# Tensor-engine issue order in the first half-step of each attention layer, and the sync engine's DMA order between the whT stores and the first pair's loads

A Trainium2 kernel in raw Bass, reviewed for correctness before it was run.

## The reference

~~~python
import numpy as np
import jax
import jax.numpy as jnp
def _softmax(x, axis=-1):
    return jax.nn.softmax(x, axis=axis)
def _gelu(x):
    return jax.nn.gelu(x, approximate=True)
def _silu(x):
    return jax.nn.silu(x)
def _sigmoid(x):
    return jax.nn.sigmoid(x)
def _layernorm(x, axis=-1, eps=1e-05):
    m = jnp.mean(x, axis=axis, keepdims=True)
    v = jnp.var(x, axis=axis, keepdims=True)
    return (x - m) / jnp.sqrt(v + eps)
def _scatter_add(tgt, idx, src, axis=0):
    return tgt.at[idx].add(src)
def _segment_sum(src, seg, n):
    return jax.ops.segment_sum(src, seg, n)
kernel_name = 'mk_adj_preln_d2_adj_r2_3d5ef0'
def setup_inputs(seed: int=0):
    np.random.seed(seed)
    _w = jnp.asarray
    def _rec_inputs():
        import jax
        import jax.numpy as jnp
        _gk = jax.random.key(seed)
        x = -0.0005963 + 1.001 * jax.random.normal(jax.random.fold_in(_gk, 1), (3327, 256), jnp.float32)
        _a = jax.random.bernoulli(jax.random.fold_in(_gk, 2), 0.00240457, (3327, 3327))
        _af = _a.astype(jnp.float32)
        adj = _af
        return (x, adj)
    x, adj = _rec_inputs()
    def _L0_gnn_setup():
        import jax, jax.numpy as jnp
        import numpy as np
        N = 3072
        D_IN = 256
        D_OUT = 256
        DENSITY = 0.005
        key = jax.random.key(seed)
        ks = jax.random.split(key, 12)
        x = jax.random.normal(ks[0], (N, D_IN), dtype=jnp.float32)
        adj_a = (jax.random.uniform(ks[1], (N, N)) < DENSITY).astype(jnp.float32)
        adj_b = (jax.random.uniform(ks[2], (N, N)) < DENSITY).astype(jnp.float32)
        W_sa = jax.random.normal(ks[3], (D_IN, D_OUT), dtype=jnp.float32) * (1.414 / np.sqrt(D_IN + D_OUT))
        a_sa = jax.random.normal(ks[4], (1, 2 * D_OUT), dtype=jnp.float32) * (1.414 / np.sqrt(1 + 2 * D_OUT))
        stdv = 1.0 / np.sqrt(D_OUT)
        W_gcnb = jax.random.uniform(ks[5], (D_IN, D_OUT), minval=-stdv, maxval=stdv, dtype=jnp.float32)
        b_gcnb = jax.random.uniform(ks[6], (D_OUT,), minval=-stdv, maxval=stdv, dtype=jnp.float32)
        s = 1.0 / np.sqrt(2 * D_IN)
        Wa = jax.random.uniform(ks[7], (1, 2 * D_IN), minval=-s, maxval=s, dtype=jnp.float32)
        ba = jax.random.uniform(ks[8], (1,), minval=-s, maxval=s, dtype=jnp.float32)
        Wb = jax.random.uniform(ks[9], (1, 2 * D_IN), minval=-s, maxval=s, dtype=jnp.float32)
        bb = jax.random.uniform(ks[10], (1,), minval=-s, maxval=s, dtype=jnp.float32)
        return {'x': x, 'adj_a': adj_a, 'adj_b': adj_b, 'W_sa': W_sa, 'a_sa': a_sa, 'W_gcnb': W_gcnb, 'b_gcnb': b_gcnb, 'Wa': Wa, 'ba': ba, 'Wb': Wb, 'bb': bb}
    _L0_gnn_all = _L0_gnn_setup()
    _L0_gnn_in = {k: v for k, v in _L0_gnn_all.items() if k in ('W_sa', 'a_sa', 'W_gcnb', 'b_gcnb', 'Wa', 'ba', 'Wb', 'bb')}
    del _L0_gnn_all
    def _L1_gnn_setup():
        import jax, jax.numpy as jnp
        import numpy as np
        N = 4096
        D = 256
        L = 2
        NEG_SLOPE = 0.01
        def _gat_layer(x, W, adj):
            proj = x @ W
            Wh, Ws = jnp.split(proj, 2, axis=-1)
            scores = Wh @ Ws.T
            a = jax.nn.softmax(scores, axis=-1) * adj
            out = a @ Wh
            out = out + x
            return jax.nn.leaky_relu(out, NEG_SLOPE)
        key = jax.random.key(seed)
        k1, k2, k3 = jax.random.split(key, 3)
        inputs = jax.random.normal(k1, (N, D), dtype=jnp.float32)
        adj = jax.random.randint(k2, (N, N), 0, 2).astype(jnp.float32)
        W_stack = jax.random.normal(k3, (L, D, 2 * D), dtype=jnp.float32) * (1.0 / np.sqrt(D))
        return {'inputs': inputs, 'adj': adj, 'W_stack': W_stack}
    _L1_gnn_all = _L1_gnn_setup()
    _L1_gnn_in = {k: v for k, v in _L1_gnn_all.items() if k in ('W_stack',)}
    del _L1_gnn_all
    return {'x': x, 'adj': adj, 'L0_gnn_W_sa': _L0_gnn_in['W_sa'], 'L0_gnn_a_sa': _L0_gnn_in['a_sa'], 'L0_gnn_W_gcnb': _L0_gnn_in['W_gcnb'], 'L0_gnn_b_gcnb': _L0_gnn_in['b_gcnb'], 'L0_gnn_Wa': _L0_gnn_in['Wa'], 'L0_gnn_ba': _L0_gnn_in['ba'], 'L0_gnn_Wb': _L0_gnn_in['Wb'], 'L0_gnn_bb': _L0_gnn_in['bb'], 'L1_gnn_W_stack': _L1_gnn_in['W_stack']}
def reference(x, adj, L0_gnn_W_sa, L0_gnn_a_sa, L0_gnn_W_gcnb, L0_gnn_b_gcnb, L0_gnn_Wa, L0_gnn_ba, L0_gnn_Wb, L0_gnn_bb, L1_gnn_W_stack):
    import jax
    import jax.numpy as jnp
    def _L0_gnn_ref(x, adj_a, adj_b, W_sa, a_sa, W_gcnb, b_gcnb, Wa, ba, Wb, bb):
        import jax, jax.numpy as jnp
        import numpy as np
        N = 3072
        D_IN = 256
        D_OUT = 256
        DENSITY = 0.005
        type_sum_a = adj_a @ x
        type_sum_b = adj_b @ x
        attn_a = jax.nn.sigmoid(jnp.concatenate([type_sum_a, x], axis=1) @ Wa.T + ba)
        attn_b = jax.nn.sigmoid(jnp.concatenate([type_sum_b, x], axis=1) @ Wb.T + bb)
        h = x @ W_sa
        Hd = h.shape[1]
        s_left = h @ a_sa[0, :Hd]
        s_right = h @ a_sa[0, Hd:]
        scores = s_left[:, None] + s_right[None, :]
        e = jnp.where(adj_a != 0, jnp.exp(-jax.nn.leaky_relu(scores, 0.01)), 0.0)
        attn = e / (jnp.sum(e, axis=1, keepdims=True) + 1e-05)
        x_a = attn @ h
        x_b = adj_b @ (x @ W_gcnb) + b_gcnb
        return jax.nn.sigmoid(attn_a * x_a + attn_b * x_b)
    def _L1_gnn_ref(inputs, adj, W_stack):
        import jax, jax.numpy as jnp
        import numpy as np
        N = 4096
        D = 256
        L = 2
        NEG_SLOPE = 0.01
        def _gat_layer(x, W, adj):
            proj = x @ W
            Wh, Ws = jnp.split(proj, 2, axis=-1)
            scores = Wh @ Ws.T
            a = jax.nn.softmax(scores, axis=-1) * adj
            out = a @ Wh
            out = out + x
            return jax.nn.leaky_relu(out, NEG_SLOPE)
        x = inputs
        for l in range(W_stack.shape[0]):
            x = _gat_layer(x, W_stack[l], adj)
        return x
    h = jnp.maximum(_layernorm(x, axis=-1), 0.0)
    x = x + _L0_gnn_ref(h, adj, adj, L0_gnn_W_sa, L0_gnn_a_sa, L0_gnn_W_gcnb, L0_gnn_b_gcnb, L0_gnn_Wa, L0_gnn_ba, L0_gnn_Wb, L0_gnn_bb)
    h = jnp.maximum(_layernorm(x, axis=-1), 0.0)
    x = x + _L1_gnn_ref(h, adj, L1_gnn_W_stack)
    return x
_drawn_inputs = setup_inputs
def setup_inputs(seed=0):
    import zlib
    import numpy as np
    out = dict(_drawn_inputs(seed))
    spreads = {}
    factors = {'L0_gnn_a_sa': 8.0, 'L0_gnn_b_gcnb': 8.0, 'L0_gnn_Wa': 4.345, 'L1_gnn_W_stack': 3.669}
    for name, (base, spread) in spreads.items():
        noise = np.random.default_rng([zlib.crc32(name.encode()), seed]).standard_normal(out[name].shape)
        drawn = base * np.exp(spread * noise) if base else spread * noise
        out[name] = jnp.asarray(drawn.astype(out[name].dtype))
    for name, factor in factors.items():
        out[name] = (out[name] * factor).astype(out[name].dtype)
    return out
~~~

## The kernel before

This version passed the check below.

Parts that the change does not touch are left out, as marked.

~~~python
from contextlib import ExitStack
import concourse.bass as bass
from concourse import mybir
F32 = mybir.dt.float32
F32R = mybir.dt.float32r
U8 = mybir.dt.uint8
ALU = mybir.AluOpType
ACT = mybir.ActivationFunctionType
AX = mybir.AxisListType.X
P = 128
N = 3327
T = (N + P - 1) // P
NP = T * P
D = 256
K = D // P
PAIRS = T // 2
LAYERS = 2
SLOPE = 0.01
EPS_LN = 1e-5
EPS_DEN = 1e-5
GX = D + 2
HX = D + 4
WC = GX + HX + 2
X_PARTS = [(0, 8), (8, 16), (16, 22), (22, T)]
UNITS = T // 2
PART_J = [(0, 16), (16, T)]
C = 512
CHUNKS = (N + C - 1) // C
WIDTH = [C] * (CHUNKS - 1) + [NP - C * (CHUNKS - 1)]
REAL = [C] * (CHUNKS - 1) + [N - C * (CHUNKS - 1)]
BODY = 2 * CHUNKS
BACK = [(0, 7), (7, PAIRS), (PAIRS, PAIRS + 7), (PAIRS + 7, T)]
LEAD = 14
def ring(slots, last=()):
    def build(steps):
        whole = (steps - len(last)) if last else steps
        return [i % slots for i in range(whole)] + list(last)
    return build
def before(slots, i):
    n = len(slots)
    j = i - 1
    while slots[j % n] != slots[i]:
        j -= 1
    return j
STAGE = ring(6, [3])(UNITS)
WORK1 = ring(5)(UNITS)
HALF1 = ring(3, [1])(UNITS)
SBANK = ring(5)(BODY)
TBANK = ring(2)(BODY)
WORK2 = ring(5)(BODY)
HALF2 = ring(3)(BODY)
ORDER = "S0 W5 T0 S1 W6 T1 S2 S3 T2 W0 S4 T3 W1 S5 T4 W2 S6 T5 W3 T6 W4".split()
ORDER0 = "S0 S1 S2 S3 T0 T1 T2 W0 S4 T3 W1 S5 T4 W2 S6 T5 W3 T6 W4".split()
EVACUATE = {0: (1,), 1: (2, 3), 2: (4,), 3: (5,), 4: (6,)}
def two_graph_blocks(nc, xt, adjt, wx, rows, wst, out):
    ctx = ExitStack()
    with ctx:
        def sb(name, shape, dt):
            return ctx.enter_context(nc.sbuf_tensor(name, shape, dt))
        def sem(name):
            return ctx.enter_context(nc.semaphore(name))
        adj8_d = nc.dram_tensor("adj8_scratch", [PAIRS, P, T, 2 * P], U8).ap()
        whT_d = nc.dram_tensor("whT_scratch", [T, P, 2 * K * P], F32).ap()
        x1_d = nc.dram_tensor("x1_scratch", [T, P, D], F32).ap()
        X = sb("X", [P, T, D], F32)
        RA = sb("RA", [P, T, 516], F32R)
        RB = sb("RB", [P, T * 516], F32R)
        G = RB[:, :].rearrange("p (t c) -> p t c", t=T)
        WsT = RB[:, 0:2 * K * NP].rearrange("p (s k n) -> p s k n", s=2, k=K)
        ROW = sb("ROW", [P, 2, NP], F32)
        SLB = ROW[:, 0, :]
        STG = ROW[:, 1, 0:6 * C].rearrange("p (s c) -> p s c", s=6)
        WRAW0 = ROW[:, 1, 0:2 * WC].rearrange("p (k c) -> p k c", k=K)
        AROW = ROW[:, 1, 2 * WC:2 * WC + 2 * D]
        WRAW1 = ROW[:, 0, 0:K * 2 * D].rearrange("p (k c) -> p k c", k=K)
        AF = sb("AF", [P, 5, C], F32)
        HN = AF[:, 4, :].rearrange("p (h c) -> p h c", h=2)
        FR = sb("FR", [P, 9, C], F32R)
        AH, AL, RR = 0, 3, 6
        HT = [FR[:, 2 * b:2 * b + 2, :].rearrange("p s (k n) -> p s k n", k=K) for b in range(2)]
        WHS = [FR[:, 4 + 2 * b:6 + 2 * b, :].rearrange("p h (s d n) -> p h s d n", s=2, d=K) for b in range(2)]
        WSL = FR[:, 8, :].rearrange("p (s k c) -> p s k c", s=2, k=K)
        A8 = sb("A8", [P, T, 2 * P], U8)
        WX = sb("WX", [P, 2, K, WC], F32R)
        PEB = sb("PEB", [P, 2, GX], F32)
        PAB = sb("PAB", [P, 2, GX], F32)
        BIAS = sb("BIAS", [P, GX], F32)
        IDN = sb("IDN", [P, P], F32)
        MV = sb("MV", [P, T, 2], F32)
        BN = sb("BN", [P, 2, 6], F32)
        LNT = sb("LNT", [P, 6, T], F32)
        RSTD, NMR = LNT[:, 4, :], LNT[:, 5, :]
        XA = sb("XA", [P, T, 2], F32)
        SR = sb("SR", [P, T], F32)
        COL = sb("COL", [P, 48], F32)
        WV = COL[:, 0:4].rearrange("p (s k) -> p s k", s=2)
        ZZ = COL[:, 4:8].rearrange("p (h c) -> p h c", h=2)
        SG = COL[:, 8:12].rearrange("p (h c) -> p h c", h=2)
        DN = COL[:, 12:14]
        CA = COL[:, 14:16]
        MX = COL[:, 16:16 + CHUNKS]
        SM = COL[:, 24:40].rearrange("p (h c) -> p h c", h=2)
        NMX = COL[:, 40:42]
        DEN = COL[:, 42:43]
        RIN = COL[:, 43:44]
        AG = COL[:, 44:48].rearrange("p (h c) -> p h c", h=2)
        PS = ctx.enter_context(nc.psum_tensor("PS", [P, 8, C], F32))
        x_in = [sem(f"x_in{i}") for i in range(len(X_PARTS))]
        w_in = sem("w_in")
        const_in = sem("const_in")
        ident0 = sem("ident0")
        ident = sem("ident")
        stat0 = sem("stat0")
        stat = sem("stat")
        stat2 = sem("stat2")
        stat3 = sem("stat3")
        wv_step = sem("wv_step")
        w_ready = sem("w_ready")
        ln_in = sem("ln_in")
        ln_sqrt = sem("ln_sqrt")
        ln_step = sem("ln_step")
        ln_done = sem("ln_done")
        ones_set = sem("ones_set")
        hn_done = sem("hn_done")
        tp_done = sem("tp_done")
        hthi_done = sem("hthi_done")
        htlo_done = sem("htlo_done")
        sl_mm = sem("sl_mm")
        g_mm = sem("g_mm")
        h2_mm = sem("h2_mm")
        slb_done = sem("slb_done")
        ghi_done = sem("ghi_done")
        glo_done = sem("glo_done")
        h2hi_done = sem("h2hi_done")
        h2lo_done = sem("h2lo_done")
        stage_full = [sem(f"stage_full{i}") for i in range(6)]
        s_done = sem("s_done")
        bytes_out = [sem(f"bytes_out{i}") for i in range(6)]
        lr_done = sem("lr_done")
        e_done = sem("e_done")
        masked = sem("masked")
        adjr_done = sem("adjr_done")
        hi_done = sem("hi_done")
        lo_done = sem("lo_done")
        mm_done = sem("mm_done")
        first_done = sem("first_done")
        e_copied = sem("e_copied")
        a_copied = sem("a_copied")
# ... lines 149 to 168 left out
        wh_mm = sem("wh_mm")
        wshi_done = sem("wshi_done")
        wslo_done = sem("wslo_done")
        wthi_done = sem("wthi_done")
        wtlo_done = sem("wtlo_done")
        whhi_done = sem("whhi_done")
        whlo_done = sem("whlo_done")
        whT_last = sem("whT_last")
        whT_stored = [sem(f"whT_stored{b}") for b in range(2)]
        whT_full = [sem(f"whT_full{i}") for i in range(2)]
        adj8_full = [sem(f"adj8_full{i}") for i in range(2)]
        pad_zero = sem("pad_zero")
        sc_done = sem("sc_done")
        ev_done = sem("ev_done")
        max_done = sem("max_done")
        p_done = sem("p_done")
        t_done = sem("t_done")
        m_done = sem("m_done")
        ahi_done = sem("ahi_done")
        alo_done = sem("alo_done")
        av_done = sem("av_done")
        sum_step = sem("sum_step")
        rin_done = sem("rin_done")
        right_done = sem("right_done")
        o_read = sem("o_read")
        res_done = sem("res_done")
        x1_back = [sem(f"x1_back{i}") for i in range(len(BACK))]
        early_out = sem("early_out")
        late_out = sem("late_out")
        out_stored = sem("out_stored")
        block = ctx.enter_context(nc.Block())
        stage_uses = [STAGE.count(s) for s in range(6)]
        def staged(pr, u):
            return pr * (16 * stage_uses[STAGE[u]]) + 16 * (STAGE[:u].count(STAGE[u]) + 1)
        @block.sync
        def _(sp):
            for b in range(2):
                sp.sem_inc(whT_stored[b], 16)
            sp.dma_start(BIAS[:, :], rows[:, 2 * D:2 * D + GX]).then_inc(const_in, 16)
            sp.dma_start(AROW, rows[:, 0:2 * D]).then_inc(w_in, 16)
            sp.dma_start(WRAW0[:, :, 0:GX + D + 2], wx).then_inc(w_in, 16)
            for i, (t0, t1) in enumerate(X_PARTS):
                sp.dma_start(X[:, t0:t1, :], xt[:, t0:t1, :]).then_inc(x_in[i], 16)
            sp.wait_ge(w_ready, 2)
            def load_unit(pr, u, first):
                b, n = before(STAGE, u), STAGE[:u].count(STAGE[u])
                if not (first and n == 0):
                    read = sp.to_reg(pr * UNITS + (LEAD + b + 1))
                    stored = sp.to_reg(pr * (16 * stage_uses[STAGE[u]]) + 16 * n)
                    sp.wait_ge(w_ready, 2)
                    sp.wait_ge(adjr_done, read)
                    sp.wait_ge(masked, read)
                    sp.wait_ge(bytes_out[STAGE[u]], stored)
                sp.dma_start(STG[:, STAGE[u], :],
                             adjt[bass.ds(pr, 1), :, 2 * u:2 * u + 2, :].rearrange("o p j i -> p (o j i)"))\
                    .then_inc(stage_full[STAGE[u]], 16)
            for u in range(UNITS):
                load_unit(0, u, True)
            with sp.Fori(1, PAIRS) as pr:
                for u in range(UNITS):
                    load_unit(pr, u, False)
            sp.wait_ge(s_done, PAIRS * UNITS)
            for i in range(6):
                sp.wait_ge(bytes_out[i], 16 * PAIRS * stage_uses[i])
            def load_pair(layer, pr):
                for h in range(2):
                    reached = sp.to_reg(layer * (PAIRS * BODY) + pr * BODY + (LEAD + CHUNKS * (h - 1)))
                    sp.wait_ge(w_ready, 2)
                    sp.wait_ge(sc_done, reached)
                    sp.dma_start(FR[:, RR + h, :].bitcast(F32),
                                 whT_d[bass.ds(2 * pr + h, 1), :, :].rearrange("o p f -> p (o f)"))\
                      .then_inc(whT_full[h], 16)
                for g, (j0, j1) in enumerate(PART_J):
                    reached = sp.to_reg(layer * (PAIRS * BODY) + pr * BODY
                                        + (LEAD - CHUNKS + (j1 * P + C - 1) // C))
                    sp.wait_ge(w_ready, 2)
                    sp.wait_ge(m_done, reached)
                    sp.dma_start(A8[:, j0:j1, :],
                                 adj8_d[bass.ds(pr, 1), :, j0:j1, :].rearrange("o p j i -> p (o j) i"))\
                      .then_inc(adj8_full[g], 16)
            def store_whT(layer, pr, b, stored):
                reached = sp.to_reg(layer * PAIRS + pr + (1 + LEAD))
                sp.wait_ge(w_ready, 2)
                sp.wait_ge(wtlo_done, reached)
                sp.dma_start(whT_d[bass.ds(2 * pr, 2), :, :].rearrange("t p f -> p t f"),
                             FR[:, 4 + 2 * b:6 + 2 * b, :].bitcast(F32)).then_inc(stored, 16)
            with sp.Fori(0, LAYERS) as layer:
                reached = sp.to_reg(layer * (PAIRS * BODY) + (LEAD - CHUNKS))
                sp.wait_ge(w_ready, 2)
                sp.wait_ge(t_done, reached)
                sp.dma_start(WRAW1, wst[bass.ds(layer, 1), :, :, :].rearrange("o p k c -> p (o k) c"))\
                  .then_inc(w1_in, 16)
                with sp.Fori(0, (PAIRS - 1) // 2) as half:
                    for j in range(2):
                        store_whT(layer, half * 2 + j, j, whT_stored[j])
                store_whT(layer, PAIRS - 1, 0, whT_last)
                for b in range(2):
                    reached = sp.to_reg(layer * (8 * (PAIRS - 1)) + (8 * (PAIRS - 1) + 16))
                    sp.wait_ge(w_ready, 2)
                    sp.wait_ge(whT_stored[b], reached)
                load_pair(layer, 0)
                reached = sp.to_reg(layer * 16 + 16)
                sp.wait_ge(w_ready, 2)
                sp.wait_ge(whT_last, reached)
                with sp.Fori(1, PAIRS) as pr:
                    load_pair(layer, pr)
            back = ROW[:, :, :].rearrange("p h (t d) -> p (h t) d", d=D)
            for i, (t0, t1) in enumerate(BACK):
                chunks = -(-t1 * D // C) if t1 <= PAIRS else CHUNKS + -(-(t1 - PAIRS) * D // C)
                sp.wait_ge(t_done, LEAD + LAYERS * PAIRS * BODY - BODY + chunks)
                sp.dma_start(back[:, t0:t1, :], x1_d[t0:t1, :, :].rearrange("t p d -> p t d"))\
                  .then_inc(x1_back[i], 16)
            full = T - 1
            for i, (t0, t1) in enumerate(BACK):
                t1 = min(t1, full)
                sp.wait_ge((early_out, late_out)[i // 2], i % 2 + 1)
                sp.dma_start(out[t0 * P:t1 * P, :].rearrange("(t p) d -> p t d", p=P), X[:, t0:t1, :])\
                  .then_inc(out_stored, 16)
            sp.dma_start(out[full * P:N, :], X[0:N - full * P, full, :]).then_inc(out_stored, 16)
            sp.wait_ge(out_stored, 16 * len(BACK) + 16)
            sp.wait_ge(x1_stored, 16 * PAIRS)
        @block.gpsimd
        def _(pool):
            pool.sem_inc(alo_done, LEAD)
            nc.gpsimd.memset(IDN[:, :], 0.0).then_inc(ident0, 1)
            nc.gpsimd.memset(RA[:, :, D:D + 1].bitcast(F32), 1.0).then_inc(ones_set, 1)
            nc.gpsimd.memset(RA[:, :, D + 1:D + 2].bitcast(F32), 0.0).then_inc(ones_set, 1)
            pool.wait_ge(ident0, 1)
            nc.gpsimd.affine_select(out=IDN[:, :], in_=IDN[:, :], compare_op=ALU.not_equal, fill=1.0,
                                    base=0, pattern=[[-1, P]], channel_multiplier=1).then_inc(ident, 1)
            with pool.Fori(0, PAIRS) as pr:
                for u in range(UNITS):
                    s = WORK1[u]
                    reached = pool.to_reg(pr * UNITS + (LEAD + before(WORK1, u) + 1))
                    left = pool.to_reg(pr + (1 + LEAD))
                    pool.wait_ge(ident, 1)
                    if u == 0:
                        pool.wait_ge(slb_done, left)
                    if u == 4:
                        pool.wait_ge(tp_done, PAIRS + LEAD)
                    pool.wait_ge(h2lo_done, 2 * u + (2 + LEAD))
                    pool.wait_ge(lo_done, reached)
                    nc.gpsimd.tensor_tensor(
                        AF[:, s, :].rearrange("p (j i) -> p j i", j=2),
                        SLB[:, bass.ds(pr * 256, 256)].unsqueeze(1).broadcast_to([P, 2, 256]),
                        SR[:, 2 * u:2 * u + 2].unsqueeze(2).broadcast_to([P, 2, 256]),
                        ALU.add).then_inc(s_done, 1)
                    landed = pool.to_reg(staged(pr, u))
                    pool.wait_ge(ident, 1)
                    pool.wait_ge(stage_full[STAGE[u]], landed)
                    pool.wait_ge(ident, 1)
                    pool.dma_start(adj8_d[bass.ds(pr, 1), :, 2 * u:2 * u + 2, :].rearrange("o p j i -> p (o j i)"),
                                   STG[:, STAGE[u], :]).then_inc(bytes_out[STAGE[u]], 16)
            pool.wait_ge(lo_done, PAIRS * UNITS + LEAD)
            with pool.Fori(0, LAYERS) as layer:
                with pool.Fori(0, PAIRS) as pr:
                    pool.wait_ge(x_ready, layer * T + pr * 2 + 2)
                    pool.wait_ge(tp1_done, layer * PAIRS + pr + LEAD)
                    reached = pool.to_reg(layer * (PAIRS * BODY) + LEAD)
                    pool.wait_ge(ident, 1)
                    pool.wait_ge(av_done, reached)
                    nc.gpsimd.tensor_copy(HN, X[:, bass.ds(2 * pr, 2), :]).then_inc(hn1_done, 1)
                with pool.Fori(0, PAIRS) as pr:
                    for c in range(BODY):
                        w = WIDTH[c % CHUNKS]
                        pool.wait_ge(ahi_done, layer * (PAIRS * BODY) + pr * BODY + (c + 1))
                        nc.gpsimd.tensor_tensor(FR[:, AL + HALF2[c], 0:w], AF[:, WORK2[c], 0:w],
                                                FR[:, AH + HALF2[c], 0:w].bitcast(F32), ALU.subtract)\
                          .then_inc(alo_done, 1)
            back = ROW[:, :, :].rearrange("p h (t d) -> p (h t) d", d=D)
            for i, (t0, t1) in enumerate(BACK[:2]):
                pool.wait_ge(x_ready, LAYERS * T + t1)
                pool.wait_ge(x1_back[i], 16)
                nc.gpsimd.tensor_tensor(X[:, t0:t1, :], X[:, t0:t1, :], back[:, t0:t1, :], ALU.add)\
                  .then_inc(early_out, 1)
        @block.scalar
        def _(act):
            for s in (slb_done, adjr_done, e_copied):
                act.sem_inc(s, LEAD)
            act.wait_ge(ln_in, 1)
            nc.scalar.activation(LNT[:, 1, :], LNT[:, 0, :], ACT.Sqrt).then_inc(ln_sqrt, 1)
            def normalise(pr):
                act.wait_ge(tp_done, pr + LEAD)
                for h in range(2):
                    last = nc.scalar.activation(HN[:, h, :], X[:, bass.ds(2 * pr + h, 1), :].squeeze(1),
                                                ACT.Relu, scale=RSTD[:, bass.ds(2 * pr + h, 1)],
                                                bias=NMR[:, bass.ds(2 * pr + h, 1)])
                last.then_inc(hn_done, 1)
            def transposed_high(pr, b, peeled=0):
                act.wait_ge(tp_done, pr + 1 + LEAD)
                if peeled or not isinstance(pr, int):
                    act.wait_ge(h2_mm, pr * 2 - 2 + LEAD)
                nc.scalar.activation(HT[b][:, 0, :, :], PS[:, 4, :].rearrange("p (k n) -> p k n", k=K),
                                     ACT.Copy).then_inc(hthi_done, 1)
            def outputs_high(pr):
                act.wait_ge(sl_mm, pr + 1)
                nc.scalar.activation(SLB[:, bass.ds(pr * 256, 256)], PS[:, 5, 0:256], ACT.Copy)\
# ... lines 366 to 403 left out
            def post_copy(pr):
                for h in range(2):
                    if h == 0:
                        act.wait_ge(first_done, pr + 1)
                    else:
                        act.wait_ge(mm_done, pr * UNITS + (LEAD + UNITS))
                    nc.scalar.activation(PEB[:, h, :], PS[:, h, 0:GX], ACT.Copy).then_inc(e_copied, 1)
# ... lines 411 to 520 left out
            def right_part(chunks, tile, h):
                act.wait_ge(av_done, chunks + (LEAD + CHUNKS * (h + 1)))
                act.wait_ge(rin_done, tile + (h + 1))
                nc.scalar.activation(PEB[:, h % 2, 0:D], PS[:, 7, D:2 * D], ACT.Copy, scale=RIN)\
                  .then_inc(right_done, 1)
            def steps_act(chunks, tile, first, last):
                for h in range(2):
                    for k in range(CHUNKS):
                        high2(chunks, h * CHUNKS + k)
                        if k == 0 and not (first and h == 0):
                            right_part(chunks, tile, h - 1)
                        if k >= CHUNKS - 3 and not (last and h == 1):
# ... lines 533 to 551 left out
        def _(dve):
# ... lines 553 to 556 left out
            for side in range(2):
                nc.vector.tensor_tensor(PEB[:, :, 0:D] if side == 0 else PAB[:, :, 0:D],
                                        WRAW0[:, :, GX:GX + D],
                                        AROW[:, side * D:(side + 1) * D].unsqueeze(1).broadcast_to([P, K, D]),
# ... lines 561 to 591 left out
            def aggregate(i):
                dve.wait_ge(stat0, min(2 * i + 2, 2 * len(X_PARTS) - 1) if i else 2)
                for t in range(*X_PARTS[i]):
                    last = nc.vector.bn_aggr(MV[:, t, :], bn0[:, t, :])
# ... lines 596 to 599 left out
            def scales(n, t0, t1):
                v, sq, r, t, rstd, nmr = (LNT[:, i, t0:t1] for i in range(6))
                step = n * 6
                dve.wait_ge(ln_sqrt, n + 1)
                nc.vector.reciprocal(r, sq).then_inc(ln_step, 1)
                dve.wait_ge(ln_step, step + 1)
                nc.vector.tensor_tensor(t, v, r, ALU.mult).then_inc(ln_step, 1)
                dve.wait_ge(ln_step, step + 2)
                nc.vector.tensor_tensor(t, t, sq, ALU.add).then_inc(ln_step, 1)
                dve.wait_ge(ln_step, step + 3)
                nc.vector.tensor_scalar(t, t, 0.5, None, ALU.mult).then_inc(ln_step, 1)
                dve.wait_ge(ln_step, step + 4)
                nc.vector.reciprocal(rstd, t).then_inc(ln_step, 1)
                dve.wait_ge(ln_step, step + 5)
                nc.vector.tensor_tensor(nmr, MV[:, t0:t1, 0], rstd, ALU.mult).then_inc(ln_step, 1)
                dve.wait_ge(ln_step, step + 6)
                nc.vector.tensor_scalar(nmr, nmr, -1.0, None, ALU.mult).then_inc(ln_done, 1)
            bn0 = PAB[:, :, :].rearrange("p h c -> p (h c)")[:, 0:6 * T].rearrange("p (t c) -> p t c", t=T)
# ... lines 618 to 665 left out
            def post_bias(pr):
                for h in range(2):
                    if h == 0:
                        dve.wait_ge(first_done, pr + 1)
                    else:
                        dve.wait_ge(mm_done, pr * UNITS + (LEAD + UNITS))
                    nc.vector.tensor_tensor(PAB[:, h, :], PS[:, 2 + h, 0:GX], BIAS[:, :], ALU.add)\
# ... lines 673 to 784 left out
            def residual(tile, h, x):
# ... lines 786 to 788 left out
                nc.vector.scalar_tensor_tensor(x, PAB[:, h % 2, 0:D], SLOPE, PAB[:, h % 2, 0:D], ALU.mult, ALU.max)\
                  .then_inc(x_ready, 1)
            def steps_dve(chunks, tile, pr, first, last):
                for h in range(2):
                    scores = not (last and h == 1)
                    post = not (first and h == 0)
                    nxt = (h + 1) * CHUNKS
                    for k in range(CHUNKS):
# ... lines 797 to 842 left out
        def _(pe):
# ... lines 844 to 868 left out
                             lambda c, k: WX[:, c, k, 0:GX]).then_inc(g_mm, 1)
                for h in range(2):
                    pe.wait_ge(h2lo_done, pr * 2 + LEAD)
                    product3(PS[:, 2 + h, 0:HX], lambda a, k: HT[b][:, a, k, h * P:(h + 1) * P],
                             lambda c, k: WX[:, c, k, GX:GX + HX]).then_inc(h2_mm, 1)
            pe.wait_ge(ident, 1)
            pe.wait_ge(w_ready, 2)
            transpose0(0)
            with pe.Fori(0, (PAIRS - 1) // 2) as half:
                p2 = half * 2
                for j in range(2):
                    pe.wait_ge(htlo_done, p2 + (j + 1))
                    transpose0(p2 + (j + 1))
                    products0(p2 + j, j)
            pe.wait_ge(htlo_done, PAIRS)
            products0(PAIRS - 1, (PAIRS - 1) % 2)
            pe.wait_ge(glo_done, T + LEAD)
            pe.wait_ge(h2lo_done, T + LEAD)
            pe.wait_ge(ones_set, 2)
            with pe.Fori(0, PAIRS) as pr:
                for u in range(UNITS):
                    s = HALF1[u]
                    pe.wait_ge(adjr_done, pr * UNITS + (LEAD + u + 1))
                    pe.wait_ge(lo_done, pr * UNITS + (LEAD + u + 1))
                    for h in range(2):
                        if u == 0:
                            pe.wait_ge(e_copied, pr * 2 + (LEAD + h - 1))
                            pe.wait_ge(a_copied, pr * 2 + (LEAD + h - 1))
                        for jj in range(2):
                            j = 2 * u + jj
                            first, final = j == 0, j == T - 1
                            i0 = (2 * jj + h) * P
                            e_hi, e_lo, adj = (FR[:, r + s, i0:i0 + P] for r in (AH, AL, RR))
                            nc.tensor.matmul(PS[:, h, 0:GX], e_hi, RA[:, j, 0:GX], start=first, stop=False)
                            nc.tensor.matmul(PS[:, h, 0:D], e_hi, RA[:, j, GX:GX + D], start=False, stop=False)
                            nc.tensor.matmul(PS[:, h, 0:GX], e_lo, RA[:, j, 0:GX], start=False, stop=final)
                            nc.tensor.matmul(PS[:, 2 + h, 0:GX], adj, G[:, j, 0:GX], start=first, stop=False)
                            last = nc.tensor.matmul(PS[:, 2 + h, 0:GX], adj, G[:, j, GX:2 * GX],
                                                    start=False, stop=final)
                        if h == 1:
                            last.then_inc(mm_done, 1)
                        elif u == UNITS - 1:
                            last.then_inc(first_done, 1)
            def transpose2(base, pr):
                pe.wait_ge(hn1_done, base + (pr + 1))
                transpose_pair(7).then_inc(tp1_done, 1)
            def products2(base, pr, b):
                pe.wait_ge(wslo_done, base + pr + LEAD)
                for d in range(K):
                    last = product3(PS[:, 0, d * 256:(d + 1) * 256],
                                    lambda a, k: WX[:, a, k, D + d * P:D + (d + 1) * P],
                                    lambda c, k: HT[b][:, c, k, :])
                last.then_inc(ws_mm, 1)
                pe.wait_ge(wtlo_done, base + pr + LEAD)
                for d in range(K):
                    last = product3(PS[:, 1, d * 256:(d + 1) * 256],
                                    lambda a, k: WX[:, a, k, d * P:(d + 1) * P],
                                    lambda c, k: HT[b][:, c, k, :])
                last.then_inc(wt_mm, 1)
                pe.wait_ge(whlo_done, base + pr + LEAD)
                for h in range(2):
                    last = product3(PS[:, 2, h * D:(h + 1) * D],
                                    lambda a, k: HT[b][:, a, k, h * P:(h + 1) * P],
                                    lambda c, k: WX[:, c, k, 0:D])
                last.then_inc(wh_mm, 1)
            def scores(chunks, tile, c):
                h, k = c // CHUNKS % 2, c % CHUNKS
                if k == 0:
                    pe.wait_ge(whT_full[h], (tile + (c // CHUNKS - h) + 2) * 8)
                pe.wait_ge(ev_done, chunks + (LEAD + c - c % BODY + before(SBANK, c % BODY) + 1))
                wht = FR[:, RR + h, :].rearrange("p (s d n) -> p s d n", s=2, d=K)
                product3(PS[:, SBANK[c % BODY], 0:WIDTH[k]], lambda a, d: wht[:, a, d, :],
                         lambda b, d: WsT[:, b, d, k * C:k * C + WIDTH[k]]).then_inc(sc_done, 1)
            def transposes(chunks, c):
                h, k = c // CHUNKS, c % CHUNKS
                pe.wait_ge(p_done, chunks + (c + 1))
                pe.wait_ge(m_done, chunks + (LEAD + before(TBANK, c) + 1))
                for b in range(WIDTH[k] // P):
                    last = nc.tensor.transpose(PS[:, 5 + TBANK[c], b * P:(b + 1) * P],
                                               ROW[:, h, k * C + b * P:k * C + (b + 1) * P], IDN[:, :])
                last.then_inc(t_done, 1)
            def weigh(chunks, tile, c):
                h, k, i = c // CHUNKS, c % CHUNKS, c % BODY
                pe.wait_ge(alo_done, chunks + (LEAD + c + 1))
                if k == 0:
                    pe.wait_ge(o_read, tile + h + LEAD)
                blocks = WIDTH[k] // P
                for b in range(blocks):
                    j = k * (C // P) + b
                    hi, lo = (FR[:, r + HALF2[i], b * P:(b + 1) * P] for r in (AH, AL))
                    nc.tensor.matmul(PS[:, 7, :], hi, RA[:, j, 0:2 * D], start=(j == 0), stop=False)
                    last = nc.tensor.matmul(PS[:, 7, 0:D], lo, RA[:, j, 0:D], start=False, stop=(j == T - 1))
                last.then_inc(av_done, 1)
            def steps_pe(chunks, tile, first, last):
                for h in range(2):
                    for step in (ORDER0 if first and h == 0 else ORDER):
                        kind, k = step[0], int(step[1])
                        if kind == "S" and not (last and h == 1):
                            scores(chunks, tile, (h + 1) * CHUNKS + k)
                        if kind == "T":
                            transposes(chunks, h * CHUNKS + k)
                        if kind == "W" and k < CHUNKS - 2:
                            weigh(chunks, tile, h * CHUNKS + k)
                        if kind == "W" and k >= CHUNKS - 2 and not (first and h == 0):
                            weigh(chunks, tile, (h - 1) * CHUNKS + k)
            pe.wait_ge(pad_zero, 1)
            with pe.Fori(0, LAYERS) as layer:
                base = layer * PAIRS
                pe.wait_ge(w1_ready, layer + 1)
                pe.wait_ge(o_read, layer * T + LEAD)
                transpose2(base, 0)
                with pe.Fori(0, (PAIRS - 1) // 2) as half:
                    p2 = half * 2
                    for j in range(2):
                        pe.wait_ge(htlo1_done, base + (p2 + (j + 1)))
                        transpose2(base, p2 + (j + 1))
                        products2(base, p2 + j, j)
                pe.wait_ge(htlo1_done, base + PAIRS)
                products2(base, PAIRS - 1, (PAIRS - 1) % 2)
                pe.wait_ge(wslo_done, base + PAIRS + LEAD)
                pe.wait_ge(wtlo_done, base + PAIRS + LEAD)
                pe.wait_ge(whlo_done, base + PAIRS + LEAD)
                chunks0, tile0 = layer * (PAIRS * BODY), layer * T
                for k in range(CHUNKS):
                    scores(chunks0, tile0, k)
                steps_pe(chunks0, tile0, True, False)
                with pe.Fori(1, PAIRS - 1) as pr:
                    steps_pe(chunks0 + pr * BODY, tile0 + pr * 2, False, False)
                steps_pe(chunks0 + (PAIRS - 1) * BODY, tile0 + (T - 2), False, True)
                for k in (CHUNKS - 2, CHUNKS - 1):
                    weigh(chunks0 + (PAIRS - 1) * BODY, tile0 + (T - 2), CHUNKS + k)
def kernel(x, adj, L0_gnn_W_sa, L0_gnn_a_sa, L0_gnn_W_gcnb, L0_gnn_b_gcnb, L0_gnn_Wa, L0_gnn_ba,
           L0_gnn_Wb, L0_gnn_bb, L1_gnn_W_stack):
    import numpy as np
    import concourse.bacc as bacc
    from concourse.bass_utils import run_bass_kernel_spmd
    x, adj = np.asarray(x), np.asarray(adj)
    xt = np.zeros((NP, D), x.dtype)
    xt[:N] = x
    xt = np.ascontiguousarray(xt.reshape(T, P, D).transpose(1, 0, 2))
    adjt = np.zeros((NP, NP), adj.dtype)
    adjt[:N, :N] = adj
    adjt = np.ascontiguousarray(adjt.reshape(PAIRS, 2 * P, T, P).transpose(0, 3, 2, 1))
    wa, wb = np.asarray(L0_gnn_Wa), np.asarray(L0_gnn_Wb)
    wx = np.concatenate([np.asarray(L0_gnn_W_gcnb), wa[:, :D].T, wb[:, :D].T, np.asarray(L0_gnn_W_sa),
                         wa[:, D:].T, wb[:, D:].T], axis=1)
    wx = np.ascontiguousarray(wx.reshape(K, P, -1).transpose(1, 0, 2))
    rows = np.concatenate([np.asarray(L0_gnn_a_sa)[0], np.asarray(L0_gnn_b_gcnb), np.asarray(L0_gnn_ba),
                           np.asarray(L0_gnn_bb)])
    rows = np.ascontiguousarray(np.broadcast_to(rows, (P, rows.size)))
    wst = np.ascontiguousarray(np.asarray(L1_gnn_W_stack).reshape(LAYERS, K, P, 2 * D).transpose(0, 2, 1, 3))
    nc = bacc.Bacc("TRN2", target_bir_lowering=False, num_devices=1)
    arrays = {"xt": xt, "adjt": adjt, "wx": wx, "rows": rows, "wst": wst}
    args = [nc.dram_tensor(n, a.shape, mybir.dt.from_np(a.dtype), kind="ExternalInput").ap()
            for n, a in arrays.items()]
    out = nc.dram_tensor("out", (N, D), F32, kind="ExternalOutput").ap()
    two_graph_blocks(nc, *args, out)
    r = run_bass_kernel_spmd(nc, [arrays], core_ids=[0])
    return r.results[0]["out"]
~~~

## The change

The change drops the separate `ORDER0` list, so the first tile of each attention layer uses the same interleaving of scores, transposes and weighting matmuls as every other tile. On the sync engine, the first pair's `whT` and adjacency loads go out before the last `whT` store. Those loads then no longer wait for the last projection pair. They still wait for every `whT_stored` count, and the last store is still awaited before later pairs are loaded.

~~~diff
--- before.py
+++ after.py
@@ -49,9 +49,8 @@
 TBANK = ring(2)(BODY)
 WORK2 = ring(5)(BODY)
 HALF2 = ring(3)(BODY)
 ORDER = "S0 W5 T0 S1 W6 T1 S2 S3 T2 W0 S4 T3 W1 S5 T4 W2 S6 T5 W3 T6 W4".split()
-ORDER0 = "S0 S1 S2 S3 T0 T1 T2 W0 S4 T3 W1 S5 T4 W2 S6 T5 W3 T6 W4".split()
 EVACUATE = {0: (1,), 1: (2, 3), 2: (4,), 3: (5,), 4: (6,)}
 def two_graph_blocks(nc, xt, adjt, wx, rows, wst, out):
     ctx = ExitStack()
     with ctx:
@@ -260,14 +259,14 @@
                   .then_inc(w1_in, 16)
                 with sp.Fori(0, (PAIRS - 1) // 2) as half:
                     for j in range(2):
                         store_whT(layer, half * 2 + j, j, whT_stored[j])
-                store_whT(layer, PAIRS - 1, 0, whT_last)
                 for b in range(2):
                     reached = sp.to_reg(layer * (8 * (PAIRS - 1)) + (8 * (PAIRS - 1) + 16))
                     sp.wait_ge(w_ready, 2)
                     sp.wait_ge(whT_stored[b], reached)
                 load_pair(layer, 0)
+                store_whT(layer, PAIRS - 1, 0, whT_last)
                 reached = sp.to_reg(layer * 16 + 16)
                 sp.wait_ge(w_ready, 2)
                 sp.wait_ge(whT_last, reached)
                 with sp.Fori(1, PAIRS) as pr:
@@ -960,9 +959,9 @@
                     last = nc.tensor.matmul(PS[:, 7, 0:D], lo, RA[:, j, 0:D], start=False, stop=(j == T - 1))
                 last.then_inc(av_done, 1)
             def steps_pe(chunks, tile, first, last):
                 for h in range(2):
-                    for step in (ORDER0 if first and h == 0 else ORDER):
+                    for step in (ORDER):
                         kind, k = step[0], int(step[1])
                         if kind == "S" and not (last and h == 1):
                             scores(chunks, tile, (h + 1) * CHUNKS + k)
                         if kind == "T":
~~~

## The check

The check is the build for the chip, then a run in the instruction-level simulator with its race detector on. The run must end, and the outputs must be finite and agree with the reference within bounds. The ways it can end:

A. it passes
B. a data race: two accesses to the same memory (SBUF, PSUM or DRAM) that nothing orders, a PSUM bank conflict among them
C. a semaphore race: a wait that different increments can meet, or an increment or clear that is not ordered with a wait and can change what the wait sees
D. deadlock or hang: instructions wait on each other for ever, whether the build finds the cycle, the simulator stops, or the run times out
E. NaN or inf turns up in an output or on the way
F. wrong values: finite, but they differ from the reference by more than the check allows
G. a read of memory that was never written or still holds another tile's data, or an access out of bounds
H. the build refuses the kernel: no space, an operand or instruction that the hardware rules do not allow, or a check of the builder such as low-precision accumulation
I. the chip stops the program with an error

## The review, before the run

Sizes: T = 26, PAIRS = 13, CHUNKS = 7, BODY = 14, LEAD = 14.

**SBUF under the earlier load.** `load_pair(layer, 0)` writes `FR[6]`, `FR[7]` and `A8`. `WHS[1]` is `FR[6:8]` and `WHS[0]` is `FR[4:6]`. Pair 12 is even, so the delayed store reads `FR[4:6]`, which the load does not touch. The last user of `FR[6:8]` is the store of pair 11. The waits on `whT_stored[b]` still stand before the load. Each `b` gets 16 at the start and 6 × 16 = 96 per layer, and the wait asks for 112, then 208. This covers every looped store and the conversions behind it, because each store waits for `wtlo_done`. The dropped wait on pair 12's `wtlo_done` protected nothing in `FR[6:8]` or `A8` that the visible code shows.

**DRAM.** The load reads `whT_d[0:2]`, stored by pair 0 and awaited. The late store writes `whT_d[24:26]`. Only pair 12's load reads that, after `sp.wait_ge(whT_last, reached)`, which still follows the store and precedes the `Fori(1, PAIRS)` loop.

**Sync-engine deadlock.** Before the late store, SP waits for `sc_done` at 182·layer + 7 and + 14, and for `m_done` at 182·layer + 11 and + 14. In layer 0 the LEAD credits meet these. In layer 1 they need only layer 0's work. Nothing before the store needs this layer's attention steps, so `whT_last` cannot be caught in a cycle.

**Reuse of `FR[4:6]`.** This deserves the least trust. GpSimd writes `FR[AL + HALF2[c]]`, that is `FR[4]` and `FR[5]` at c = 1 and 2, while the late store must have finished reading. GpSimd itself waits only for `ahi_done`, and no visible line links that to `whT_last`. The old order had the same need: no visible wait made GpSimd wait for the store there either, and that version passed the race detector. The Trainium skill's DMA page says SP's queue gives no general completion order, so an explicit wait in the omitted Scalar or Vector lines is the likely cover. Such a wait works in either order. If the old cover were only the later loads completing on the same queue, the swap would expose a race.

**Tensor order.** With W5 and W6 skipped by `not (first and h == 0)`, the first half becomes S0 T0 S1 T1 S2 S3 T2 W0, then continues as before. Only T0 moves ahead of S1–S3, and T1 ahead of S2 and S3. T0 and T1 need `p_done` for chunks 0 and 1 of tile 0. All seven scores of tile 0 are issued before `steps_pe`, so the maximum and exponentials should need nothing from S1–S3. A cycle needs the hidden Scalar or Vector prologue to consume S1–S3 before exponentiating tile 0. The steady sequence already runs T0 before S1 with the same `steps_dve` shape.

**PSUM banks.** S0–S3 are c = 7..10 in banks 2, 3, 4, 0. `before(SBANK, ·)` gives chunks 2..5, all of tile 0. S4 needs chunk 6; S5 and S6 need chunks 7 and 8, evacuated after S0 and S1. T0 and T1 use banks 5 and 6 behind `m_done` at chunks + 13 and + 14, the previous body's last readers. T2 needs mask 0. W stays in bank 7. No new bank sharing appears.

**Counts.** The number of scores, transposes and weighting steps is unchanged, so `sc_done`, `t_done` and `av_done` totals hold. `whT_last` still gains 16 per layer, matching `layer * 16 + 16`. `whT_full` and `adj8_full` increments keep their order.

**Numerics and build.** The accumulation order inside each product and across W0..W6 is unchanged. No shape, dtype or allocation changes. `(ORDER)` is just the list, and `ORDER0` has no remaining visible use. The likely cost is time: the tensor engine idles at T0 while the first softmax finishes.

Chances: A 78%, B 10%, C 2%, D 6%, E 0.5%, F 2%, G 0.5%, H 0.5%, I 0.5%.

Forecast: A

## The result

The version failed with a data race.

~~~text
RaceCondition: Single-core race (core 0)
WRITE(FR) without proper synchronization with prior op READ(FR) that updates whT_last to 16, but this WRITE only waited on whT_last >= 0. The prior op is SDMA packets on HWDGE queue of SP (qSPDynamicHW) engines 0,1,2,3,4,5,6,7,8,9,10,11,12,13,14,15 (#193 on engine 0).
Prior Instruction I-385 :  SP DMACopy wait:S[wtlo_done]>=R[SP_tmp_381] out=[dt.float32@whT_scratch_set+1572864:[[512, 128], [65536, 2], [1, 512]]] in=[dt.float32@FR_set+2048:[[4608, 128], [512, 2], [1, 512]]] queue=qSPDynamicHW mode=Copy oob_is_err=True cce_op=AluOpType.bypass single_packet=False ant_dge_precooked=True  update:S[whT_last]+=16
Current Instruction I-717 :  PL TensorTensor wait:S[ahi_done]>=R[Pool_tmp_714] out=[dt.float32r@FR_set+2048:[[4608, 128], [1, 512]]] in=[dt.float32@AF_set+512:[[2560, 128], [1, 512]], dt.float32@FR_set+512:[[4608, 128], [1, 512]]] op=AluOpType.subtract  update:S[alo_done]++1
~~~

## The repair

A later version passed the same check. Against the failing version:

~~~diff
--- before.py
+++ after.py
@@ -321,18 +321,21 @@
             pool.wait_ge(lo_done, PAIRS * UNITS + LEAD)
             with pool.Fori(0, LAYERS) as layer:
                 with pool.Fori(0, PAIRS) as pr:
                     pool.wait_ge(x_ready, layer * T + pr * 2 + 2)
                     pool.wait_ge(tp1_done, layer * PAIRS + pr + LEAD)
                     reached = pool.to_reg(layer * (PAIRS * BODY) + LEAD)
                     pool.wait_ge(ident, 1)
                     pool.wait_ge(av_done, reached)
                     nc.gpsimd.tensor_copy(HN, X[:, bass.ds(2 * pr, 2), :]).then_inc(hn1_done, 1)
+                stored = pool.to_reg(layer * 16 + 16)
+                pool.wait_ge(ident, 1)
+                pool.wait_ge(whT_last, stored)
                 with pool.Fori(0, PAIRS) as pr:
                     for c in range(BODY):
                         w = WIDTH[c % CHUNKS]
                         pool.wait_ge(ahi_done, layer * (PAIRS * BODY) + pr * BODY + (c + 1))
                         nc.gpsimd.tensor_tensor(FR[:, AL + HALF2[c], 0:w], AF[:, WORK2[c], 0:w],
                                                 FR[:, AH + HALF2[c], 0:w].bitcast(F32), ALU.subtract)\
                           .then_inc(alo_done, 1)
             back = ROW[:, :, :].rearrange("p h (t d) -> p (h t) d", d=D)
             for i, (t0, t1) in enumerate(BACK[:2]):
~~~

## Why

The fault is a write-after-read hazard on `FR[4]`, exposed by moving `store_whT(layer, PAIRS - 1, 0, whT_last)` below `load_pair(layer, 0)`.

The message can be decoded from the code:

- **I-385** is the last store of layer 0. Its destination offset 1572864 is 24 × 65536, so it writes `whT_d[24:26]`, pair 12. Its source `FR_set+2048` is 4 × 512, so it reads `FR[4:6]`. It raises `whT_last` to 16.
- **I-717** is GpSimd's subtraction in the loop over `c`. Its output is `FR[4]`, so `HALF2[c]` is 1. Its inputs are `AF[1]` and `FR[1]`, so `WORK2[c]` is 1. In a 14-step body only c = 1 has both c % 3 = 1 and c % 5 = 1. The trip is pair 0 of layer 0: the attention steps of later pairs need scores from `whT` loads that SP issues only after `sp.wait_ge(whT_last, reached)`.

GpSimd waits there only for `ahi_done`. Step c = 0 writes `FR[3]`, outside the store's source. Step c = 1 is the first to hit it.

Before the change the code held no visible wait on `whT_last` for this write either. Order came through the DMA queue. SP issued the store of `FR[4:6]` and then, on the same queue, `load_pair(layer, 0)`. Both transfers span 128 partitions and so use the same 16 engines. The load's completion raised `whT_full`, which `scores` waits for, and the scores lead through the softmax chain to `ahi_done` and GpSimd. Some middle links lie in lines left out. The Trainium skill's page on DMA says that, within one queue of one engine, a later descriptor's completion guarantees that an earlier one has finished reading, though not writing. A finished read is all this hazard needs.

After the change the load precedes the store, so its completion says nothing about the store. In layer 0 the store itself waits for `wtlo_done` to reach 27 (12 + 1 + 14). PE waits for the same 27 before its first score (`base + PAIRS + LEAD`). From there the store's read and the attention steps run side by side, and nothing shown makes c = 1 wait for the store. Hence "only waited on whT_last >= 0".

The repair adds `pool.wait_ge(whT_last, stored)` with `stored` = `layer * 16 + 16`, before GpSimd's subtraction loop. The value is 16 in layer 0 and 32 in layer 1, exactly what the one store per layer produces. GpSimd runs in program order, so the wait covers `FR[4]` at c = 1 and `FR[5]` at c = 2. It is a real cure: the full count means the transfer is complete. The line `pool.wait_ge(ident, 1)` beside it asks for a count GpSimd had already awaited, and it orders nothing here.

The repair leaves both the new store position and the single `ORDER` list in place, and that version passed. The new issue order of the tensor engine is therefore no fault in itself. The old order would not have covered the store either, as far as the printed code shows: S0 to S3 of the first half-step wait on `whT_full[1]`, whose load now also goes out before the store. Restoring the old store position should also remove the race, by bringing back the queue order (not run).

The evidence does not show the left-out lines. That the queue was the only cover before is inferred from the old version passing, the new one failing, and the rule above.

## On a chip

The hazard is real on a chip: nothing in the code shown orders the write against the store's read, so GpSimd could overwrite `FR[4]` while it is still being stored, and `whT_d[24]` would then give wrong scores for the last pair. Since seven score steps and a softmax lie between, the store may usually win; no timing was shown, and this rests on the code and on the skill's DMA page, which says the completion semaphore is what shows a transfer has finished.

## The review in hindsight

The review put its finger on the right buffer and the right writer: `FR[AL + HALF2[c]]`, slots 4 and 5 at c = 1 and 2, against the late store. It also wrote the cause outright: "If the old cover were only the later loads completing on the same queue, the swap would expose a race." It then forecast A and gave B only 10%.

The step that went wrong is "an explicit wait in the omitted Scalar or Vector lines is the likely cover". The old version's pass was taken as evidence for an unseen wait, although the visible code already held an explanation, complete but for the left-out softmax links: store, then load on the same queue, then `whT_full`, then `scores`. The review set that aside with "SP's queue gives no general completion order". The page says that of a later DMA that runs on fewer engines, and it gives no such order for a descriptor's writes. Here both transfers use the same 16 engines and the store only reads `FR`, and for reads the page does give an order to a later completion on the same engine and queue.

With that explanation in view, the swapped lines visibly removed the only known ordering, and the printed GpSimd loop waits for nothing but `ahi_done`. The checks on the tensor order, the banks and the counts agree with the run of the repaired version.

## What to carry to other kernels

When DMAs on one queue change places, list every buffer that the moved DMA reads, and ask who overwrites it and through which completion that writer learns the read is over. A later load on the same queue and engines can silently guard an earlier store's source; moving the store behind the load removes the guard without touching a single wait. When the old version passed with no visible wait, look for such implied order before supposing a hidden one, and give the overwriting engine its own wait on the store's semaphore.
